# A change to a kernel

A Trainium2 kernel in Tile for eight cores. Each change is traced through the code before it is run; then its result is given, and at the end why.

## The inputs

From the reference program:

~~~python
kernel_name = 'mk_vit_tower_d1_tok_img1024_r4_126472'
~~~

The reference program's inputs, by name, type and shape, before any split over the cores:

~~~text
x: bfloat16 [16, 4, 128, 256]
L0_tok_w1: bfloat16 [32, 128]
L0_tok_b1: bfloat16 [32]
L0_tok_w2: bfloat16 [512, 32]
L0_tok_b2: bfloat16 [512]
L0_attn_Wq: bfloat16 [256, 256]
L0_attn_Wk: bfloat16 [256, 256]
L0_attn_Wv: bfloat16 [256, 256]
L0_attn_Wo: bfloat16 [256, 256]
L0_attn_rel_emb: bfloat16 [32, 16]
L0_ffn_Wg: bfloat16 [256, 8]
L0_ffn_bg: bfloat16 [8]
L0_ffn_W1: bfloat16 [8, 256, 1024]
L0_ffn_b1: bfloat16 [8, 1024]
L0_ffn_W2: bfloat16 [8, 1024, 256]
L0_ffn_b2: bfloat16 [8, 256]
~~~

## The kernel

This version passes the check below.

~~~python
import numpy as np
import ml_dtypes
import concourse.bass as bass
import concourse.tile as tile
from concourse import mybir
from concourse.libnrt import PhysicalAddress
from concourse.replica_groups import get_dma_mask_from_physical, logical_to_physical_core_id
BF = mybir.dt.bfloat16
F32 = mybir.dt.float32
ALU = mybir.AluOpType
ACT = mybir.ActivationFunctionType
AX = mybir.AxisListType
NB, G, C, D = 2, 4, 128, 256
NE, HID = 8, 1024
NS = 512
EPS_LN = 1e-5
EPS_MOE = 1e-12
def input_shard_spec():
    return {"x": (("core_a", "core_b", "hbm"), None, None, None)}
def _buckets():
    rel = np.arange(-127, 128)
    nb = 16
    out = (rel > 0).astype(np.int32) * nb
    a = np.abs(rel)
    rp = np.maximum(a, 1).astype(np.float32)
    large = 8 + (np.log(rp / np.float32(8)) / np.float32(np.log(128 / 8)) * np.float32(8)).astype(np.float32)
    large = np.minimum(np.floor(large + np.float32(1e-5)).astype(np.int32), nb - 1)
    return out + np.where(a < 8, a, large)
def _consts_a():
    ident = np.eye(128)
    oh = np.zeros((128, 256))
    oh[_buckets(), np.arange(255)] = 1.0
    return np.concatenate([ident, oh], 1).astype(ml_dtypes.bfloat16)
def _consts_b():
    p = np.arange(128)
    anti = np.eye(128)[::-1]
    tri = (p[:, None] < p[None, :]).astype(np.float64)
    iota = np.broadcast_to(np.arange(512)[None, :] - 256, (128, 512)).astype(np.float64)
    iota8 = np.broadcast_to(np.arange(8)[None, :], (128, 8)).astype(np.float64)
    ones = np.ones((128, 128))
    krow = np.where(p % 32 == 16, -1.0, 0.0)[:, None] * np.ones((1, 2))
    return np.concatenate([anti, tri, iota, ones, krow, iota8], 1).astype(ml_dtypes.bfloat16)
def kernel(tc, ins, outs):
    nc = tc.nc
    out = outs[0]
    cda = nc.inline_tensor(_consts_a(), name="kconsts_a")
    cdb = nc.inline_tensor(_consts_b(), name="kconsts_b")
    import contextlib
    with contextlib.ExitStack() as es:
        sb = es.enter_context(tc.sbuf_pool(name="sb", bufs=1))
        wk = es.enter_context(tc.sbuf_pool(name="wk", bufs=2))
        pacc = es.enter_context(tc.psum_pool(name="pacc", bufs=1))
        pp = es.enter_context(tc.psum_pool(name="pp", bufs=2))
        def ps(shape, dt=F32):
            return pp.tile(shape, dt, name="ps", tag="ps", bufs=2)
        def pq(shape, dt=F32):
            return pp.tile(shape, dt, name="pq", tag="pq", bufs=4)
        def warm(n):
            junk = pq([128, 512])
            for _ in range(n):
                nc.tensor.matmul(junk[:], lhsT=ident, rhs=xs[:, 0, 0:2, :].rearrange("p g d -> p (g d)"), start=True, stop=True, skip_group_check=True)
        xs = sb.tile([128, NB, G, D], BF, name="xs")
        csta = sb.tile([128, 384], BF, name="csta")
        cstb = sb.tile([128, 906], BF, name="cstb")
        w1r = sb.tile([32, 128], BF, name="w1r")
        w2r = sb.tile([128, 128], BF, name="w2r")
        b1c = sb.tile([32, 1], BF, name="b1c")
        b2g = sb.tile([128, 4], BF, name="b2g")
        rel = sb.tile([32, 16], BF, name="rel")
        wr = [sb.tile([128, 2, 256], BF, name=f"wr{i}") for i in range(4)]
        Hk = sb.tile([128, 16, 128], BF, name="Hk")
        W1 = [sb.tile([128, 2, HID], BF, name=f"W1_{e}") for e in range(NE)]
        W2 = [sb.tile([128, 8, D], BF, name=f"W2_{e}") for e in range(NE)]
        wg = sb.tile([128, 2, NE], BF, name="wg")
        bgb = sb.tile([128, NE], BF, name="bgb")
        fb1 = sb.tile([128, HID], BF, name="fb1")
        nc.vector.memset(fb1[:], 0.0)
        fb2 = sb.tile([8, D], BF, name="fb2")
        x = ins["x"]
        nc.sync.dma_start(out=csta[:], in_=cda[:, :])
        nc.gpsimd.dma_start(out=rel[:], in_=ins["L0_attn_rel_emb"][:, :])
        nc.scalar.dma_start(out=w1r[:], in_=ins["L0_tok_w1"][:, :])
        nc.sync.dma_start(out=xs[:].rearrange("c b g d -> c (b g) d"), in_=x[:, :, :, :].rearrange("b g c d -> c (b g) d"))
        nc.gpsimd.dma_start(out=w2r[:], in_=ins["L0_tok_w2"][:, :].rearrange("(c g) h -> c (g h)", g=4))
        nc.gpsimd.dma_start(out=b1c[:], in_=ins["L0_tok_b1"][:].unsqueeze(1))
        nc.gpsimd.dma_start(out=b2g[:], in_=ins["L0_tok_b2"][:].rearrange("(c g) -> c g", g=4))
        for i, n in enumerate(["Wq", "Wk", "Wv", "Wo"]):
            nc.sync.dma_start(out=wr[i][:], in_=ins["L0_attn_" + n][:, :].rearrange("(c p) d -> p c d", p=128))
        nc.sync.dma_start(out=cstb[:], in_=cdb[:, :])
        nc.sync.dma_start(out=wg[:], in_=ins["L0_ffn_Wg"][:, :].rearrange("(k p) e -> p k e", p=128))
        nc.sync.dma_start(out=bgb[:], in_=ins["L0_ffn_bg"][:].partition_broadcast(128))
        nc.sync.dma_start(out=fb1[0:8, :], in_=ins["L0_ffn_b1"][:, :])
        nc.sync.dma_start(out=fb2[:], in_=ins["L0_ffn_b2"][:, :])
        for e in range(NE):
            nc.sync.dma_start(out=W1[e][:], in_=ins["L0_ffn_W1"][e, :, :].rearrange("(k p) h -> p k h", p=128))
            nc.sync.dma_start(out=W2[e][:], in_=ins["L0_ffn_W2"][e, :, :].rearrange("(c p) d -> p c d", p=128))
        ident = csta[:, 0:128]
        oneh = csta[:, 128:384]
        anti = cstb[:, 0:128]
        tri = cstb[:, 128:256]
        iota = cstb[:, 256:768]
        onesb = cstb[:, 768:896]
        krow = cstb[:, 896:897]
        iota8 = cstb[:, 898:906]
        qkpad = [sb.tile([128, 2, 16, 32], BF, name=f"qkpad{i}") for i in range(2)]
        nc.gpsimd.memset(qkpad[0][:], 0.0)
        nc.gpsimd.memset(qkpad[1][:], 0.0)
        vaug = [sb.tile([128, 16, 17], BF, name=f"vaug{b}") for b in range(NB)]
        mpad = [sb.tile([128, 4, 128], BF, name=f"mpad{b}") for b in range(NB)]
        for b in range(NB):
            nc.gpsimd.memset(vaug[b][:], 1.0)
            nc.gpsimd.memset(mpad[b][:], 0.0)
        onef = sb.tile([128, 1], F32, name="onef")
        nc.vector.memset(onef[:], 1.0)
        ind8 = sb.tile([128, NE, 256], BF, name="ind8")
        nc.gpsimd.tensor_copy(ind8[:], ident[:, 0:8].unsqueeze(2).to_broadcast([128, NE, 256]))
        mhalf = sb.tile([128, 1], F32, name="mhalf")
        nc.vector.memset(mhalf[:], -0.5)
        ETY = mybir.EngineType
        es.enter_context(tc.manual_schedule(engines={ETY.PE, ETY.Activation, ETY.DVE, ETY.Pool}))
        hbs = [None] * 4
        tpws = [None] * 4
        def hankel(i, lo=0, hi=32):
            if lo == 0:
                hbs[i] = pq([128, 32, 16])
            for kk in range(lo, hi):
                k0 = 32 * i + kk
                nc.tensor.matmul(hbs[i][:, kk, :], lhsT=oneh[0:32, k0:k0 + 128], rhs=rel[:], start=(kk == 0), stop=True, skip_group_check=True)
        def hk_evac(i):
            nc.scalar.copy(Hk[:, :, 32 * i:32 * i + 32], hbs[i][:].rearrange("p k h -> p h k"))
        w1t = sb.tile([128, 32], BF, name="w1t")
        w2t = sb.tile([32, 4, 128], BF, name="w2t")
        wT = [qkpad[0], qkpad[1], sb.tile([128, 2, 256], BF, name="wTv"), sb.tile([128, 2, 256], BF, name="wTo")]
        def weight_t(i):
            tpw = (pq if i < 2 else ps)([128, 2, 256], BF)
            for dk in range(2):
                for ec in range(2):
                    nc.tensor.transpose(tpw[:, dk, ec * 128:(ec + 1) * 128], wr[i][:, ec, dk * 128:(dk + 1) * 128], ident)
            tpws[i] = tpw
        def wt_evac(i):
            tpw = tpws[i]
            if i < 2:
                dst = qkpad[i][:, :, :, 0:16]
                src = tpw[:].rearrange("p k (h c) -> p k h c", c=16)
                if i == 0:
                    nc.scalar.mul(dst, src, 0.25)
                else:
                    nc.scalar.copy(dst, src)
            else:
                nc.scalar.copy(wT[i][:], tpw[:])
        tp = ps([128, 32], BF)
        nc.tensor.transpose(tp[:], w1r[:], ident[:32, :32])
        nc.vector.tensor_copy(w1t[:], tp[:])
        hankel(0)
        hk_evac(0)
        hankel(1)
        hk_evac(1)
        aps = ps([128, NB, 32])
        for b in range(NB):
            for g in range(G):
                for dj in range(2):
                    nc.tensor.matmul(aps[:, b, :], lhsT=xs[:, b, g, dj * 128:(dj + 1) * 128], rhs=w1t[:],
                                     start=(g == 0 and dj == 0), stop=(g == G - 1 and dj == 1))
        asb = sb.tile([128, NB, 32], F32, name="asb")
        nc.vector.tensor_copy(asb[:], aps[:])
        weight_t(0)
        wt_evac(0)
        hps = ps([32, NB])
        for b in range(NB):
            nc.tensor.matmul(hps[:, b:b + 1], lhsT=asb[:, b, :], rhs=onef[:], start=True, stop=True)
        tp = ps([32, 4, 128], BF)
        for g in range(4):
            nc.tensor.transpose(tp[:, g, :], w2r[:, g * 32:(g + 1) * 32], ident)
        weight_t(1)
        hankel(2, 0, 8)
        pre = sb.tile([32, NB], F32, name="pre")
        nc.vector.tensor_scalar(pre[:], hps[:], 1.0 / D, b1c[:], ALU.mult, ALU.add)
        sq = sb.tile([32, NB], F32, name="sq")
        nc.vector.scalar_tensor_tensor(sq[:], pre[:], 0.044715, pre[:], ALU.mult, ALU.mult)
        nc.vector.scalar_tensor_tensor(sq[:], sq[:], 1.0, pre[:], ALU.add, ALU.mult)
        nc.vector.tensor_scalar(w2t[:], tp[:], 0.5, 0.0, ALU.mult, ALU.add)
        th = sb.tile([32, NB], F32, name="th")
        nc.scalar.activation(th[:], sq[:], ACT.Tanh, scale=0.7978845608028654)
        wt_evac(1)
        hh = sb.tile([32, NB], BF, name="hh")
        nc.vector.scalar_tensor_tensor(hh[:], th[:], 1.0, pre[:], ALU.add, ALU.mult)
        lps = ps([128, NB, G])
        for g in range(G):
            nc.tensor.matmul(lps[:, :, g], lhsT=w2t[:, g, :], rhs=hh[:], start=True, stop=True)
        hankel(2, 8, 32)
        lg = sb.tile([128, NB, G], F32, name="lg")
        nc.vector.tensor_tensor(lg[:], lps[:], b2g[:].unsqueeze(1).to_broadcast([128, NB, G]), ALU.add)
        mx = sb.tile([128, NB], F32, name="mx")
        nc.vector.tensor_reduce(mx[:], lg[:], AX.X, ALU.max, negate=True)
        ex = sb.tile([128, NB, G], F32, name="ex")
        sm = sb.tile([128, NB], F32, name="sm")
        for b in range(NB):
            nc.scalar.activation(ex[:, b, :], lg[:, b, :], ACT.Exp, bias=mx[:, b:b + 1], accum_out=sm[:, b:b + 1])
        rsm = sb.tile([128, NB], F32, name="rsm")
        hk_evac(2)
        hankel(3)
        hk_evac(3)
        diag = sb.tile([128, NB, G, 128], BF, name="diag")
        acc = [pacc.tile([128, D], F32, name=f"acc{b}")[:] for b in range(NB)]
        wts = sb.tile([128, NB, G], F32, name="wts")
        def gate(b, g, two):
            if two:
                nc.vector.tensor_scalar(diag[:, b, g, :], ident, ex[:, b, g:g + 1], rsm[:, b:b + 1], ALU.mult, ALU.mult)
            else:
                nc.vector.tensor_scalar(diag[:, b, g, :], ident, wts[:, b, g:g + 1], 0.0, ALU.mult, ALU.add)
            nc.tensor.matmul(acc[b], lhsT=diag[:, b, g, :], rhs=xs[:, b, g, :], start=(g == 0), stop=False,
                             skip_group_check=True)
        def gate_w(b):
            nc.vector.tensor_scalar(wts[:, b, :], ex[:, b, :], rsm[:, b:b + 1], 0.0, ALU.mult, ALU.add)
        nc.vector.reciprocal(rsm[:, 0:1], sm[:, 0:1])
        gate(0, 0, True)
        gate_w(0)
        gate(0, 1, True)
        nc.vector.reciprocal(rsm[:, 1:2], sm[:, 1:2])
        gate(0, 2, False)
        gate_w(1)
        gate(0, 3, False)
        for g in range(G):
            gate(1, g, False)
        weight_t(2)
        weight_t(3)
        wt_evac(2)
        wt_evac(3)
        sts = {}
        def bn(b, n):
            st = sb.tile([128, 6], F32, name=f"st{n}{b}")
            nc.vector.bn_stats(st[:], acc[b])
            sts[b, n] = st
        mvs, rss = {}, {}
        def aggregate(b, n):
            mv = sb.tile([128, 2], F32, name=f"mv{n}{b}")
            nc.vector.bn_aggr(mv[:], sts[b, n][:])
            mvs[b, n] = mv
        def rstd(b, n):
            rs = sb.tile([128, 1], F32, name=f"rs{n}{b}")
            nc.vector.tensor_scalar(rs[:], mvs[b, n][:, 1:2], EPS_LN, 0.0, ALU.add, ALU.add)
            nc.gpsimd.tensor_tensor(rs[:], rs[:], mhalf[:], ALU.pow)
            rss[b, n] = rs
        def normalize(b, n, dst):
            nc.vector.tensor_scalar(dst, acc[b], mvs[b, n][:, 0:1], rss[b, n][:], ALU.subtract, ALU.mult)
        hn2 = sb.tile([128, NB, D], BF, name="hn2")
        h2T = sb.tile([128, 2, NB, 128], BF, name="h2T")
        def both(shape, name, dt=BF):
            return [sb.tile(shape, dt, name=f"{name}{b}") for b in range(NB)]
        hn = both([128, D], "hn")
        hnT = both([128, 2, 128], "hnT")
        Qs = both([128, 4, 128], "Qs")
        Ks = both([128, 4, 128], "Ks")
        Ms = both([128, 4, 128], "Ms")
        P = both([128, 4, 4, 128], "P")
        rc = both([128, 16], "rc", F32)
        ctx = both([128, 16, 16], "ctx")
        ctxT = both([128, 2, 128], "ctxT")
        def transpose_h(b):
            tpx = ps([128, 2, 128], BF)
            for k in range(2):
                nc.tensor.transpose(tpx[:, k, :], hn[b][:, k * 128:(k + 1) * 128], ident)
            (nc.scalar.copy if b else nc.vector.tensor_copy)(hnT[b][:], tpx[:])
        def project(b):
            kps = ps([128, 4, 128])
            qps = ps([128, 4, 128])
            for dst, w in ((kps, wT[1]), (qps, wT[0])):
                for j in range(4):
                    for k in range(2):
                        nc.tensor.matmul(dst[:, j, :], lhsT=w[:, k, 4 * j:4 * j + 4, :].rearrange("p h c -> p (h c)"),
                                         rhs=hnT[b][:, k, :], start=(k == 0), stop=(k == 1))
            nc.scalar.activation(Ks[b][:], kps[:], ACT.Identity, bias=krow)
            (nc.scalar.copy if b else nc.vector.tensor_copy)(Qs[b][:], qps[:])
        def values(b):
            vps = (pq if b else ps)([128, 16, 16])
            for k in range(2):
                nc.tensor.matmul(vps[:].rearrange("p h c -> p (h c)"), lhsT=hnT[b][:, k, :], rhs=wT[2][:, k, :], start=(k == 0), stop=(k == 1))
            (nc.vector.tensor_copy if b else nc.scalar.copy)(vaug[b][:, :, 0:16], vps[:])
        def bias_in(S, half, n):
            nc.tensor.matmul(S[n][:], lhsT=anti, rhs=Hk[:, 2 * half + n:16:4, :], start=True, stop=False, skip_group_check=True)
        def scores_a(half):
            S = [pq([128, 4, 128]) for _ in range(2)]
            for n in range(2):
                bias_in(S, half, n)
            return S
        def scores_b(b, half, S):
            for j in range(4):
                for n in range(len(S)):
                    i = 2 * half + n
                    r = slice(32 * i, 32 * i + 32)
                    nc.tensor.matmul(S[n][:, j, :], lhsT=Qs[b][r, j, :], rhs=Ks[b][r, j, :], start=False, stop=True, skip_group_check=True)
            for n in range(len(S)):
                i = 2 * half + n
                nc.vector.tensor_reduce(mpad[b][:, :, 32 * i + 16], S[n][:], AX.X, ALU.max)
        def maxes(b):
            mps = (pq if b else ps)([128, 4, 128])
            if b == 0:
                nc.tensor.matmul(mps[:], lhsT=ident, rhs=Qs[b][:], start=True, stop=False, skip_group_check=True)
            for j in range(4):
                nc.tensor.matmul(mps[:, j, :], lhsT=mpad[b][:, j, :], rhs=ident, start=(b == 1 and j == 0), stop=True, skip_group_check=True)
            if b == 0:
                nc.scalar.copy(Ms[b][:], mps[:])
            else:
                nc.vector.tensor_tensor(Ms[b][:], mps[:], Qs[b][:], ALU.add)
        def probs_a(half, pool):
            T = [pool([128, 4, 128]) for _ in range(2)]
            for n in range(2):
                i = 2 * half + n
                for j in range(4):
                    nc.tensor.matmul(T[n][:, j, :], lhsT=Hk[:, 4 * j + i, :], rhs=anti, start=(j == 0), stop=False, skip_group_check=True)
            return T
        def probs_b(b, half, T):
            for j in range(4):
                for n in range(2):
                    i = 2 * half + n
                    r = slice(32 * i, 32 * i + 32)
                    nc.tensor.matmul(T[n][:, j, :], lhsT=Ks[b][r, j, :], rhs=Ms[b][r, j, :], start=False, stop=True, skip_group_check=True)
            for n in range(2):
                nc.scalar.activation(P[b][:, 2 * half + n, :, :], T[n][:], ACT.Exp)
        cxs = [None] * NB
        def context(b):
            cx = pq([128, 16, 17])
            for i in range(4):
                for j in range(4):
                    h = 4 * j + i
                    nc.tensor.matmul(cx[:, h, :], lhsT=P[b][:, i, j, :], rhs=vaug[b][:, h, :], start=(i == 0 and j == 0), stop=True, skip_group_check=True)
            cxs[b] = cx
        def context_n(b):
            cx = cxs[b]
            nc.vector.reciprocal(rc[b][:], cx[:, :, 16])
            nc.vector.tensor_tensor(ctx[b][:], cx[:, :, 0:16], rc[b][:].unsqueeze(2).to_broadcast([128, 16, 16]), ALU.mult)
        def context_t(b):
            ctxf = ctx[b][:].rearrange("p h c -> p (h c)")
            tpc = pq([128, 2, 128], BF)
            for k in range(2):
                nc.tensor.transpose(tpc[:, k, :], ctxf[:, k * 128:(k + 1) * 128], ident)
            nc.scalar.copy(ctxT[b][:], tpc[:])
        def project_out(b):
            for k in range(2):
                nc.tensor.matmul(acc[b], lhsT=ctxT[b][:, k, :], rhs=wT[3][:, k, :], start=False, stop=False, skip_group_check=True)
        hc = both([128, D], "hc")
        def transpose_h2(b):
            src = hc[b][:]
            tpx = ps([128, 2, 128], BF)
            for k in range(2):
                nc.tensor.transpose(tpx[:, k, :], src[:, k * 128:(k + 1) * 128], ident)
            nc.scalar.copy(h2T[:, :, b, :], tpx[:])
        bn(0, 1)
        aggregate(0, 1)
        rstd(0, 1)
        bn(1, 1)
        aggregate(1, 1)
        normalize(0, 1, hn[0][:])
        rstd(1, 1)
        A = [pq([128, 4, 128]) for _ in range(2)]
        bias_in(A, 0, 0)
        transpose_h(0)
        bias_in(A, 0, 1)
        normalize(1, 1, hn[1][:])
        project(0)
        B = scores_a(1)
        transpose_h(1)
        scores_b(0, 0, A + B)
        project(1)
        A = scores_a(0)
        scores_b(1, 0, A)
        values(0)
        B = scores_a(1)
        maxes(0)
        scores_b(1, 1, B)
        A = probs_a(0, ps)
        probs_b(0, 0, A)
        B = probs_a(1, pq)
        maxes(1)
        probs_b(0, 1, B)
        values(1)
        A = probs_a(0, ps)
        probs_b(1, 0, A)
        B = probs_a(1, pq)
        probs_b(1, 1, B)
        context(0)
        context_n(0)
        warm(1)
        context(1)
        warm(1)
        context_t(0)
        context_n(1)
        project_out(0)
        warm(1)
        bn(0, 2)
        context_t(1)
        project_out(1)
        aggregate(0, 2)
        nm0 = sb.tile([128, 1], F32, name="nm0")
        nc.vector.tensor_scalar(nm0[:], mvs[0, 2][:, 0:1], -1.0, 0.0, ALU.mult, ALU.add)
        nc.scalar.activation(hc[0][:], acc[0], ACT.Identity, bias=nm0[:])
        rstd(0, 2)
        bn(1, 2)
        aggregate(1, 2)
        nc.vector.tensor_scalar(hc[1][:], acc[1], mvs[1, 2][:, 0:1], 0.0, ALU.subtract, ALU.add)
        rstd(1, 2)
        warm(2)
        transpose_h2(0)
        b2t = sb.tile([128, 2, NE], F32, name="b2t")
        tpb = ps([128, 2, NE], BF)
        for dj in range(2):
            nc.tensor.transpose(tpb[:, dj, :], fb2[:, dj * 128:(dj + 1) * 128], ident[:8, :8])
        warm(1)
        gl = sb.tile([128, NB, NE], F32, name="gl")
        top = sb.tile([128, NB, 8], F32, name="top")
        idx = sb.tile([128, NB, 8], mybir.dt.uint32, name="idx")
        eq = sb.tile([128, NB, 2, NE], BF, name="eq")
        lt = sb.tile([128, NB, 2, NE], BF, name="lt")
        i8 = iota8.unsqueeze(1).to_broadcast([128, 2, NE])
        gpss = [None] * NB
        def router(b):
            gpss[b] = ps([128, NE])
            for k in range(2):
                nc.tensor.matmul(gpss[b][:], lhsT=h2T[:, k, b, :], rhs=wg[:, k, :], start=(k == 0), stop=(k == 1))
        def logits(b):
            nc.vector.scalar_tensor_tensor(gl[:, b, :], gpss[b][:], rss[b, 2][:], bgb[:], ALU.mult, ALU.add)
        def top8(b):
            nc.vector.max(top[:, b, :], gl[:, b, :])
        def top_idx(b):
            nc.vector.max_index(idx[:, b, :], top[:, b, :], gl[:, b, :])
        def choices(b, dst, op):
            ib = idx[:, b, 0:2].unsqueeze(2).to_broadcast([128, 2, NE])
            nc.vector.tensor_tensor(dst[:, b, :, :], i8, ib, op)
        rps = {}
        def ranks(b):
            if b == 0:
                rps[0] = pq([128, NB, NE])
                rps[1] = pq([1, 2, NE])
            pps, cps = rps[0], rps[1]
            for bb in range(NB):
                mm = [(onesb, lt[:, b, r, :]) for r in range(2)]
                if bb == b:
                    mm += [(tri, eq[:, b, r, :]) for r in range(2)]
                elif bb > b:
                    mm += [(onesb, eq[:, b, r, :]) for r in range(2)]
                for n, (l, r_) in enumerate(mm):
                    nc.tensor.matmul(pps[:, bb, :], lhsT=l, rhs=r_, start=(b == 0 and bb == 0 and n == 0), stop=(b == 1 and n == len(mm) - 1), skip_group_check=True)
            for v, src in enumerate((eq, lt)):
                for r in range(2):
                    nc.tensor.matmul(cps[:, v, :], lhsT=onesb[:, 0:1], rhs=src[:, b, r, :], start=(b == 0 and v == 0 and r == 0), stop=(b == 1 and r == 1), skip_group_check=True)
        router(0)
        nc.scalar.copy(b2t[:], tpb[:])
        transpose_h2(1)
        warm(1)
        router(1)
        logits(0)
        top8(0)
        logits(1)
        top_idx(0)
        top8(1)
        choices(0, eq, ALU.is_equal)
        top_idx(1)
        choices(0, lt, ALU.is_gt)
        choices(1, eq, ALU.is_equal)
        choices(1, lt, ALU.is_gt)
        for b in range(NB):
            nc.scalar.activation(hn2[:, b, :], hc[b][:], ACT.Copy, scale=rss[b, 2][:])
        warm(2)
        ranks(0)
        ranks(1)
        pps, cps = rps[0], rps[1]
        ge = sb.tile([128, NB, NE], F32, name="ge")
        nc.vector.tensor_tensor(ge[:], top[:], top[:, :, 0:1].to_broadcast([128, NB, NE]), ALU.subtract)
        nc.scalar.activation(ge[:], ge[:], ACT.Exp)
        gpre = sb.tile([128, 1], F32, name="gpre")
        nc.scalar.activation(gpre[:], ge[:, 0, 0:1], ACT.Gelu)
        warm(2)
        sall = sb.tile([128, NB], F32, name="sall")
        ssel = sb.tile([128, NB], F32, name="ssel")
        pm = sb.tile([128, NB, 2, NE], F32, name="pm")
        for b in range(NB):
            nc.vector.scalar_tensor_tensor(pm[:, b, :, :], pps[:, b, :].unsqueeze(1).to_broadcast([128, 2, NE]), -256.0, eq[:, b, :, :], ALU.add, ALU.mult)
        pos = sb.tile([128, NB, 2], F32, name="pos")
        nc.vector.tensor_reduce(pos[:], pm[:], AX.X, ALU.add)
        E = sb.tile([128, NB, 2, NS], BF, name="E")
        for hf in range(2):
            cs = slice(256 * hf, 256 * hf + 256)
            for b in range(NB):
                for r in range(2):
                    nc.vector.tensor_scalar(E[:, b, r, cs], iota[:, cs], pos[:, b, r:r + 1], 0.0, ALU.is_equal, ALU.add)
        cnt = sb.tile([1, 2, NE], mybir.dt.int32, name="cnt")
        nc.vector.tensor_scalar(cnt[:, 0, :], cps[:, 0, :], 1.0, 0.0, ALU.max, ALU.add)
        nc.vector.tensor_copy(cnt[:, 1, :], cps[:, 1, :])
        nc.vector.tensor_reduce(sall[:], ge[:], AX.X, ALU.add)
        nc.vector.tensor_reduce(ssel[:], ge[:, :, 0:2], AX.X, ALU.add)
        nc.vector.scalar_tensor_tensor(ssel[:], sall[:], EPS_MOE, ssel[:], ALU.mult, ALU.max)
        nc.vector.reciprocal(ssel[:], ssel[:])
        gt = sb.tile([128, NB, 2], F32, name="gt")
        nc.vector.tensor_tensor(gt[:], ge[:, :, 0:2], ssel[:].unsqueeze(2).to_broadcast([128, NB, 2]), ALU.mult)
        hts = [None] * NE
        why = "counts and offsets of 512 choices"
        def loads(eng, v, e0, e1, lo, hi):
            _, vals = nc.values_load_multi_w_load_instructions(
                cnt[:, v, e0:e1], engines=[eng], min_val=lo, max_val=hi, skip_runtime_bounds_check_because=why)
            return list(vals)
        xgs = [None] * NE
        offs = [0] * NE
        pregs = [nc.tensor.shape_register(e) for e in range(NE)]
        aregs = [nc.scalar.shape_register(e) for e in range(NE)]
        vregs = [nc.vector.shape_register(e) for e in range(NE)]
        def shapes(eng, ety, regs, two):
            for e0 in (0, 4):
                v = loads(ety, 0, e0, e0 + 4, 1, 256)
                eng.move_shape(regs[e0:e0 + 4], [((1, n), (256, 2)) if two else ((1, n),) for n in v])
        shapes(nc.scalar, ETY.Activation, aregs, True)
        offs[1:8] = loads(ETY.DVE, 1, 1, 8, 0, NS)
        xsrt = sb.tile([128, 2, NS + 256], BF, name="xsrt")
        nc.gpsimd.memset(xsrt[:, :, NS:], 0.0)
        ysrt = sb.tile([128, 2, NS + 256], BF, name="ysrt")
        yts = [sb.tile([128, 2, 256], BF, name=f"yt{i}") for i in range(2)]
        for yt in yts:
            nc.gpsimd.memset(yt[:], 0.0)
        for hf in range(2):
            xp = ps([128, 2, 256])
            cs = slice(256 * hf, 256 * hf + 256)
            for k in range(2):
                for n in range(4):
                    nc.tensor.matmul(xp[:, k, :], lhsT=hn2[:, n // 2, k * 128:(k + 1) * 128], rhs=E[:, n // 2, n % 2, cs], start=(n == 0), stop=(n == 3))
            nc.scalar.copy(xsrt[:, 0, cs], xp[:, 0, :])
            nc.vector.tensor_copy(xsrt[:, 1, cs], xp[:, 1, :])
            if hf == 0:
                shapes(nc.vector, ETY.DVE, vregs, False)
                dg = sb.tile([128, NB, 2, 128], BF, name="dg")
                for b in range(NB):
                    for r in range(2):
                        nc.vector.tensor_scalar(dg[:, b, r, :], ident, gt[:, b, r:r + 1], 0.0, ALU.mult, ALU.add)
        def prep(e):
            if e == 0:
                xgs[e] = xsrt[:, :, 0:256]
            else:
                xg = wk.tile([128, 2, 256], BF, name="xg", bufs=4)
                nc.vector.tensor_copy(xg[:], xsrt[:, :, bass.ds(offs[e], 256)])
                xgs[e] = xg[:]
        def up(e):
            ht = wk.tile([128, 8, 256], BF, name="ht", bufs=2)
            for c2 in range(4):
                hp = pq([128, 2, 256])
                for cc in range(2):
                    c = 2 * c2 + cc
                    o = hp[:, cc, :].shape_from_register(pregs[e])
                    nc.tensor.matmul(o, lhsT=fb1[:, c * 128:(c + 1) * 128], rhs=ind8[:, e, :].shape_from_register(pregs[e]), start=True, stop=False)
                    for k in range(2):
                        nc.tensor.matmul(o, lhsT=W1[e][:, k, c * 128:(c + 1) * 128], rhs=xgs[e][:, k, :].shape_from_register(pregs[e]), start=False, stop=(k == 1))
                nc.scalar.activation(ht[:, 2 * c2:2 * c2 + 2, :].shape_from_register(aregs[e]), hp[:].shape_from_register(aregs[e]), ACT.Gelu)
            hts[e] = ht
        def down(e):
            yp = ps([128, 2, 256])
            for dj in range(2):
                for c in range(8):
                    nc.tensor.matmul(yp[:, dj, :].shape_from_register(pregs[e]), lhsT=W2[e][:, c, dj * 128:(dj + 1) * 128],
                                     rhs=hts[e][:, c, :].shape_from_register(pregs[e]), start=(c == 0), stop=(c == 7))
            yt = yts[e % 2]
            for dj in range(2):
                nc.vector.tensor_scalar(yt[:, dj, :].shape_from_register(vregs[e]), yp[:, dj, :].shape_from_register(vregs[e]), b2t[:, dj, e:e + 1], 0.0, ALU.add, ALU.add)
            if e == 0:
                nc.vector.tensor_copy(ysrt[:, :, 0:256], yt[:])
            else:
                nc.vector.tensor_copy(ysrt[:, :, bass.ds(offs[e], 256)], yt[:])
        GT = sb.tile([128, NB, 4, 128], BF, name="GT")
        def gates():
            for b in range(NB):
                gp = ps([128, 4, 128])
                for t in range(4):
                    for r in range(2):
                        nc.tensor.matmul(gp[:, t, :], lhsT=E[:, b, r, t * 128:(t + 1) * 128], rhs=dg[:, b, r, :], start=(r == 0), stop=(r == 1))
                nc.scalar.copy(GT[:, b, :, :], gp[:])
        if True:
            shapes(nc.tensor, ETY.PE, pregs, False)
            prep(0)
            prep(1)
            prep(2)
            up(0)
            for e in range(NE):
                if e + 3 < NE:
                    prep(e + 3)
                if e + 1 < NE:
                    up(e + 1)
                if e == 1:
                    gates()
                down(e)
        ys = []
        for t in range(4):
            tp = pq([128, D], BF)
            for dj in range(2):
                nc.tensor.transpose(tp[:, dj * 128:(dj + 1) * 128], ysrt[:, dj, t * 128:(t + 1) * 128], ident)
            y = sb.tile([128, D], BF, name=f"y{t}")
            if t % 2 == 0:
                nc.vector.tensor_copy(y[:], tp[:])
            else:
                nc.scalar.copy(y[:], tp[:])
            ys.append(y)
        for b in range(NB):
            for t in range(4):
                nc.tensor.matmul(acc[b], lhsT=GT[:, b, t, :], rhs=ys[t][:], start=False, stop=(t == 3), skip_group_check=True)
        mine = [sb.tile([128, D], BF, name=f"mine{b}") for b in range(NB)]
        every = [sb.tile([128, 8, D], BF, name=f"every{b}") for b in range(NB)]
        nc.vector.tensor_copy(mine[0][:], acc[0])
        nc.scalar.copy(mine[1][:], acc[1])
        ov = out[:, :, :].rearrange("(r b) p d -> b p r d", b=NB)
        with tc.collective(replica_groups=[list(range(8))], shared_outs=[ev[:] for ev in every], sems=2 * NB) as cc:
            for arm in tc.SwitchCoreId([ETY.Pool, ETY.SP, ETY.Activation], n=512):
                rank = arm.logical % 8
                root = PhysicalAddress.from_phys(logical_to_physical_core_id(arm.logical - rank, arm.node_id_4), node_id=arm.node_id_4)
                if rank:
                    mask = get_dma_mask_from_physical(arm.pa.phys, root.phys)
                    for b in range(NB):
                        cc.remote_dma(every[b][:, rank, :], mine[b][:], remote_sem=cc.sems[2 * b + rank // 4],
                                      pid=root.pnc, routing_id=root.rid, dma_engine_mask=mask)
                else:
                    cc.wait_entry_barrier(synchronizes=[ev[:] for ev in every])
                    engs = [nc.sync, nc.scalar]
                    for b in range(NB):
                        engs[b].dma_start(out=ov[b, :, 0, :], in_=mine[b][:])
                    for b in range(NB):
                        for k in range(2):
                            grp = range(4 * k + (k == 0), 4 * k + 4)
                            inc = 0
                            for r in grp:
                                peer = logical_to_physical_core_id(arm.logical + r, arm.node_id_4)
                                inc += get_dma_mask_from_physical(peer, arm.pa.phys).bit_count()
                            cc.wait_inc(cc.sems[2 * b + k], inc, acquire=[every[b][:, grp[0]:grp[-1] + 1, :]])
                    for b in range(NB):
                        for k in range(2):
                            grp = range(4 * k + (k == 0), 4 * k + 4)
                            engs[k].dma_start(out=ov[b, :, grp[0]:grp[-1] + 1, :], in_=every[b][:, grp[0]:grp[-1] + 1, :])
~~~

## The check

Each version is built for the chip and then run in the instruction-level simulator with its race detector on. The run must end, and the outputs must be finite and agree with the reference within bounds. A version can fail by a data race, a semaphore race, a deadlock, NaN or inf, wrong values, a read of memory that it has not written, or a refusal by the build. The simulator fills memory that was never written with NaN and refuses most reads of bytes that still belong to an earlier tile. Tile gives a tile its slot at its first write; tiles of one tag take their slots in the order in which the code first writes them, while other ready work may be reordered; a deadlock over slots is found when the kernel is built. The race detector takes semaphore waits and drains, with what follows from them, as order. Queue order serves between TensorE's matmuls and transposes, except in the row-tile case below; on another engine it does not order a compute instruction's write after an earlier compute instruction's read, whatever the distance. It also counts as data races, when nothing orders them, two engines on one PSUM bank and 32-partition quadrant, reads included; two matmuls from different row tiles of one tiling mode into one bank and quadrant; and two Pool instructions in which different Q7 cores both read or both write the same 16 partitions, the cores being counted from each operand's start partition. A wait on an engine's compute instruction covers its earlier compute instructions. Most reads of SBUF or PSUM bytes last written under another tensor's name are refused, padding included.

## Change 1, to the kernel above

~~~diff
--- before.py
+++ after.py
@@ -105,10 +105,10 @@
         qkpad = [sb.tile([128, 2, 16, 32], BF, name=f"qkpad{i}") for i in range(2)]
         nc.gpsimd.memset(qkpad[0][:], 0.0)
         nc.gpsimd.memset(qkpad[1][:], 0.0)
-        vaug = [sb.tile([128, 16, 17], BF, name=f"vaug{b}") for b in range(NB)]
+        vaug = sb.tile([128, NB, 16, 17], BF, name="vaug")
+        nc.gpsimd.memset(vaug[:], 1.0)
         mpad = [sb.tile([128, 4, 128], BF, name=f"mpad{b}") for b in range(NB)]
         for b in range(NB):
-            nc.gpsimd.memset(vaug[b][:], 1.0)
             nc.gpsimd.memset(mpad[b][:], 0.0)
         onef = sb.tile([128, 1], F32, name="onef")
         nc.vector.memset(onef[:], 1.0)
@@ -212,26 +212,11 @@
                              skip_group_check=True)
         def gate_w(b):
             nc.vector.tensor_scalar(wts[:, b, :], ex[:, b, :], rsm[:, b:b + 1], 0.0, ALU.mult, ALU.add)
-        nc.vector.reciprocal(rsm[:, 0:1], sm[:, 0:1])
-        gate(0, 0, True)
-        gate_w(0)
-        gate(0, 1, True)
-        nc.vector.reciprocal(rsm[:, 1:2], sm[:, 1:2])
-        gate(0, 2, False)
-        gate_w(1)
-        gate(0, 3, False)
-        for g in range(G):
-            gate(1, g, False)
-        weight_t(2)
-        weight_t(3)
-        wt_evac(2)
-        wt_evac(3)
-        sts = {}
+        sts, mvs, rss = {}, {}, {}
         def bn(b, n):
             st = sb.tile([128, 6], F32, name=f"st{n}{b}")
             nc.vector.bn_stats(st[:], acc[b])
             sts[b, n] = st
-        mvs, rss = {}, {}
         def aggregate(b, n):
             mv = sb.tile([128, 2], F32, name=f"mv{n}{b}")
             nc.vector.bn_aggr(mv[:], sts[b, n][:])
@@ -241,6 +226,22 @@
             nc.vector.tensor_scalar(rs[:], mvs[b, n][:, 1:2], EPS_LN, 0.0, ALU.add, ALU.add)
             nc.gpsimd.tensor_tensor(rs[:], rs[:], mhalf[:], ALU.pow)
             rss[b, n] = rs
+        nc.vector.reciprocal(rsm[:, 0:1], sm[:, 0:1])
+        for g in range(G):
+            gate(0, g, True)
+        nc.vector.reciprocal(rsm[:, 1:2], sm[:, 1:2])
+        gate_w(1)
+        gate(1, 0, False)
+        bn(0, 1)
+        gate(1, 1, False)
+        aggregate(0, 1)
+        gate(1, 2, False)
+        rstd(0, 1)
+        gate(1, 3, False)
+        weight_t(2)
+        weight_t(3)
+        wt_evac(2)
+        wt_evac(3)
         def normalize(b, n, dst):
             nc.vector.tensor_scalar(dst, acc[b], mvs[b, n][:, 0:1], rss[b, n][:], ALU.subtract, ALU.mult)
         hn2 = sb.tile([128, NB, D], BF, name="hn2")
@@ -271,11 +272,12 @@
                                          rhs=hnT[b][:, k, :], start=(k == 0), stop=(k == 1))
             nc.scalar.activation(Ks[b][:], kps[:], ACT.Identity, bias=krow)
             (nc.scalar.copy if b else nc.vector.tensor_copy)(Qs[b][:], qps[:])
-        def values(b):
-            vps = (pq if b else ps)([128, 16, 16])
-            for k in range(2):
-                nc.tensor.matmul(vps[:].rearrange("p h c -> p (h c)"), lhsT=hnT[b][:, k, :], rhs=wT[2][:, k, :], start=(k == 0), stop=(k == 1))
-            (nc.vector.tensor_copy if b else nc.scalar.copy)(vaug[b][:, :, 0:16], vps[:])
+        def values():
+            vps = pq([128, NB, 16, 16])
+            for b in range(NB):
+                for k in range(2):
+                    nc.tensor.matmul(vps[:, b, :, :].rearrange("p h c -> p (h c)"), lhsT=hnT[b][:, k, :], rhs=wT[2][:, k, :], start=(k == 0), stop=(k == 1))
+            nc.vector.tensor_copy(vaug[:, :, :, 0:16], vps[:])
         def bias_in(S, half, n):
             nc.tensor.matmul(S[n][:], lhsT=anti, rhs=Hk[:, 2 * half + n:16:4, :], start=True, stop=False, skip_group_check=True)
         def scores_a(half):
@@ -323,7 +325,7 @@
             for i in range(4):
                 for j in range(4):
                     h = 4 * j + i
-                    nc.tensor.matmul(cx[:, h, :], lhsT=P[b][:, i, j, :], rhs=vaug[b][:, h, :], start=(i == 0 and j == 0), stop=True, skip_group_check=True)
+                    nc.tensor.matmul(cx[:, h, :], lhsT=P[b][:, i, j, :], rhs=vaug[:, b, h, :], start=(i == 0 and j == 0), stop=True, skip_group_check=True)
             cxs[b] = cx
         def context_n(b):
             cx = cxs[b]
@@ -345,12 +347,9 @@
             for k in range(2):
                 nc.tensor.transpose(tpx[:, k, :], src[:, k * 128:(k + 1) * 128], ident)
             nc.scalar.copy(h2T[:, :, b, :], tpx[:])
-        bn(0, 1)
-        aggregate(0, 1)
-        rstd(0, 1)
+        normalize(0, 1, hn[0][:])
         bn(1, 1)
         aggregate(1, 1)
-        normalize(0, 1, hn[0][:])
         rstd(1, 1)
         A = [pq([128, 4, 128]) for _ in range(2)]
         bias_in(A, 0, 0)
@@ -364,17 +363,16 @@
         project(1)
         A = scores_a(0)
         scores_b(1, 0, A)
-        values(0)
         B = scores_a(1)
+        scores_b(1, 1, B)
         maxes(0)
-        scores_b(1, 1, B)
         A = probs_a(0, ps)
         probs_b(0, 0, A)
         B = probs_a(1, pq)
         maxes(1)
         probs_b(0, 1, B)
-        values(1)
         A = probs_a(0, ps)
+        values()
         probs_b(1, 0, A)
         B = probs_a(1, pq)
         probs_b(1, 1, B)
@@ -385,10 +383,10 @@
         warm(1)
         context_t(0)
         context_n(1)
+        warm(1)
+        context_t(1)
         project_out(0)
-        warm(1)
         bn(0, 2)
-        context_t(1)
         project_out(1)
         aggregate(0, 2)
         nm0 = sb.tile([128, 1], F32, name="nm0")
@@ -448,20 +446,18 @@
         transpose_h2(1)
         warm(1)
         router(1)
-        logits(0)
-        top8(0)
-        logits(1)
-        top_idx(0)
-        top8(1)
-        choices(0, eq, ALU.is_equal)
-        top_idx(1)
-        choices(0, lt, ALU.is_gt)
-        choices(1, eq, ALU.is_equal)
-        choices(1, lt, ALU.is_gt)
+        for b in range(NB):
+            logits(b)
+            top8(b)
+            top_idx(b)
+            choices(b, eq, ALU.is_equal)
+            choices(b, lt, ALU.is_gt)
+            if b == 0:
+                warm(1)
+                ranks(0)
+                warm(2)
         for b in range(NB):
             nc.scalar.activation(hn2[:, b, :], hc[b][:], ACT.Copy, scale=rss[b, 2][:])
-        warm(2)
-        ranks(0)
         ranks(1)
         pps, cps = rps[0], rps[1]
         ge = sb.tile([128, NB, NE], F32, name="ge")
@@ -469,7 +465,7 @@
         nc.scalar.activation(ge[:], ge[:], ACT.Exp)
         gpre = sb.tile([128, 1], F32, name="gpre")
         nc.scalar.activation(gpre[:], ge[:, 0, 0:1], ACT.Gelu)
-        warm(2)
+        warm(3)
         sall = sb.tile([128, NB], F32, name="sall")
         ssel = sb.tile([128, NB], F32, name="ssel")
         pm = sb.tile([128, NB, 2, NE], F32, name="pm")
~~~

### Trace

1. The hunks, in order.
 - `vaug` becomes one tile `[128, NB, 16, 17]` with one Pool memset.
 - The gate block moves below the `bn`/`aggregate`/`rstd` definitions. All four b=0 gates take the two-scalar form, `gate_w(0)` goes, and `bn(0, 1)`, `aggregate(0, 1)`, `rstd(0, 1)` sit between the b=1 gates.
 - `values()` handles both batches in one `pq` tile `[128, NB, 16, 16]`, evacuated by one VectorE copy.
 - `context` indexes `vaug[:, b, h, :]`.
 - `normalize(0, 1, ...)` leads the attention part.
 - `scores_b(1, 1, B)` moves before `maxes(0)`, and `values()` follows the second `probs_a(0, ps)`.
 - `context_t(1)` moves before `project_out(0)`, with a `warm(1)` in front.
 - The router choices run batch by batch, with `warm(1)`, `ranks(0)`, `warm(2)` inside; a later `warm(2)` becomes `warm(3)`.

2. `vaug` bytes and names. Per partition it takes 2·16·17·2 = 1088 bytes, against two tiles of 544, so space barely moves. `nc.gpsimd.memset(vaug[:], 1.0)` writes every element, column 16 included. The copy rewrites columns 0..15, and `context` reads 0..16. Old uses `vaug[b]` were in the memset, `values` and `context`, and all three are edited. Every byte has a writer under the new name.

3. Gates. For b=0, `gate(0, g, True)` reads `ex[:, 0, g:g+1]` and `rsm[:, 0:1]`, the latter written by `reciprocal(rsm[:, 0:1], ...)` just ahead. Both pointer scalars are F32, and the Trainium skill's Vector engine page asks that two such scalars share a dtype. `wts[:, 0, :]` now has no writer; is it read? `gate(..., False)` appears only with b=1, and `gate_w(1)` precedes `gate(1, 0, False)`, after the second reciprocal. The unwritten half is never read.

4. Does `bn(0, 1)` race with PE? It reads `acc[0]` after `gate(0, 3)`, the last gate matmul into it; Tile places the wait on that matmul. The concurrent `gate(1, 0)` writes `acc[1]`, a `pacc` tile with its own name, padded to its own bank. A VectorE read and a TensorE write on different banks do not collide. The next writer of `acc[0]` is `project_out(0)`, after `normalize(0, 1)`, tracked as a write after read. Two fp32 accumulators of 256 columns, one per bank, also mean that `start=True` of `gate(1, 0)` clears no bit of `acc[0]`.

5. `rstd(0, 1)` creates `rs10`, writes it on VectorE, then Pool raises it in place with `mhalf` (memset much earlier). `normalize(0, 1)` reads it afterwards. Each is a cross-engine dependence on a tile, which Tile fences. The dicts `sts, mvs, rss` are bound before any call, and `bn(0, 1)` is called once only, so names do not repeat.

6. `values()` in PSUM. `[128, 2, 16, 16]` fp32 is 512 values, 2048 bytes: exactly one bank. The order is b=0 k=0 (start), k=1, then b=1 k=0 (start), k=1. Could the second `start` damage b=0? By the PSUM page, `first_mm` clears bits over the bank, not data; b=0's sum is already complete and gets no more matmuls. Its columns 0..255 stay, and b=1 fills 256..511. The copy follows all four. Its source is contiguous; its destination steps are 272, 17 and 1, three free dimensions starting at element-aligned bf16 addresses. VectorE may read PSUM and write SBUF.

7. Inputs of `values()`: `hnT[0]`, `hnT[1]` are written in `transpose_h` and never overwritten (bufs=1 with distinct names). `wT[2]` comes from `wt_evac(2)`. `context(0)` is later than `values()` in code, so both halves of `vaug` are ready by dependence.

8. Slots of `pq` (4), run by hand from the b=1 scores. `A` takes s0, s1; `scores_b(1, 0, A)` ends with the VectorE reductions that release them. `B` takes s2, s3 and is released by `scores_b(1, 1, B)`. `probs_a(1, pq)` takes s0, s1. `maxes(1)` takes s2. The exps of `probs_b(0, 1, B)` release s0, s1. `values()` takes s3. The second `probs_a(1, pq)` (two tiles), `cx` of b=0 and the junk tile take the four slots freed by those exps, the `Ms[1]` add and the `vaug` copy. Never more than four are live in code order, and each release is issued by an instruction earlier in code. With each of the four engines running in code order, no cycle forms.

9. Slots of `ps` (2): `kps`, `qps` of `project(1)`, then `mps` of `maxes(0)`, then two for `probs_a(0, ps)`. The second of these needs `mps` freed by `nc.scalar.copy(Ms[b][:], mps[:])`, already issued. The exps of `probs_b(0, 0, A)` free both before the next `probs_a(0, ps)`. Does `values()` between that allocation and `probs_b(1, 0, A)` ask for a third? It now takes `pq`, so no.

10. Row tiles. `scores_b` and `probs_b` matmuls take 32-partition row tiles i, each writing its own `S[n]`/`T[n]` bank. On reuse of a bank there is a reader (a reduction or exp) whose completion the next writer awaits, so tiles of different i are separated by semaphores. `vps`, junk and `cx` use all 128 rows. The reorder of `scores_b(1, 1, B)` and `maxes(0)` gives no bank to two row tiles. `maxes(0)` reads `mpad[0]`, complete since `scores_b(0, 0, A + B)`, and `maxes(1)` comes after both b=1 halves.

11. Context tail. PE order: context(0), junk, context(1), junk, `context_t(0)`, junk, `context_t(1)`, `project_out(0)`, `project_out(1)`. `context_t(1)` needs `ctx[1]` from `context_n(1)`, which VectorE has before `bn(0, 2)`. `bn(0, 2)` waits on `project_out(0)`, which waits on ACT's `ctxT[0]` copy. Nothing waits on something later in code. `bn(0, 2)` may overlap `project_out(1)`: `acc[0]` against `acc[1]`, separate banks.

12. Router. In trip b=0 VectorE does `logits`, `top8`, `top_idx`, `choices` into `eq[:, 0]`, `lt[:, 0]`; PE then does junk and `ranks(0)`. In trip b=1 VectorE writes `eq[:, 1]`, `lt[:, 1]`, while `ranks(0)` reads only index 0: disjoint bytes. `gpss[1]` stays in its `ps` slot until `logits(1)`; no `ps` tile is first written between, the next being `xp`.

13. Does `warm(2)` between `ranks(0)` and `ranks(1)` break accumulation? `pps` and `cps` hold two `pq` banks and junk another; its `start` clears only its own bank's bits. `pps` has one start, at (b, bb, n) = (0, 0, 0); column block bb=1 finds clear bits and overwrites, and `ranks(1)` adds. `cps` behaves likewise. `warm(3)` is one more tile, three live at most. `up(0)` asks for slots after the `pm` and `cnt` reads.

14. Weighing: every moved read has its writer earlier, the slot counts close, and values are computed as before. The riskiest new access is the second `start` in the shared `vps` bank, closed by the k=1 matmul of b=0 preceding it and by bits, not data, being cleared. No fault was found; the forecast is that the version passes.

Verdict before the run: it passes the check (chance of passing: 95 in 100).

### Result

The version passed the check.

## Why change 1 passed

A near version read memory that it had not written, or went out of bounds:

~~~text
concourse.bass_interp.WorkerFailure: Worker process crashed during simulation: 1 (exit code 1), 2 (exit code 1), 3 (exit code 1), 4 (exit code 1), 5 (exit code 1), 6 (exit code 1), 7 (exit code 1), 8 (exit code 1)
Worker 1 raised RuntimeError: Attempt to read data for sbuf tensor lt_763 (id: 103) accessed memory that's uninitialized
(The other workers' errors are in this exception's `raised`, and on stderr.)
~~~

From that version to this one:

~~~diff
--- before.py
+++ after.py
@@ -447,7 +447,4 @@
         warm(1)
         router(1)
-        warm(1)
-        ranks(0)
-        warm(2)
         for b in range(NB):
             logits(b)
@@ -456,4 +453,8 @@
             choices(b, eq, ALU.is_equal)
             choices(b, lt, ALU.is_gt)
+            if b == 0:
+                warm(1)
+                ranks(0)
+                warm(2)
         for b in range(NB):
             nc.scalar.activation(hn2[:, b, :], hc[b][:], ACT.Copy, scale=rss[b, 2][:])
~~~

The place that the near version broke is the interleaved router. `ranks(0)` now sits between the two batches' choices, and its matmuls take `lt[:, b, r, :]` and `eq[:, b, r, :]` as operands.

Here it runs inside `if b == 0:`, after `choices(b, eq, ALU.is_equal)` and `choices(b, lt, ALU.is_gt)` of the same trip. Both tiles' index 0 therefore has a writer before the read, and Tile makes the matmul wait for it. For every `bb`, `ranks(0)` indexes `b`, so it touches nothing that trip 1 writes.

The near version called `ranks(0)` before the loop. No earlier write existed to depend on, so PE read bytes that nothing had filled. The message names `lt_763`, and the code explains why `lt` comes first: `mm` begins with `(onesb, lt[:, b, r, :])`, ahead of any `eq` operand.

The deciding rule is the checker's: a matmul's read of memory that was never written is refused. Tile tracks dependencies from accesses already traced; it does not move a read behind a write that comes later in the code.

The trace in hindsight. The forecast was right. Step 12 holds the deciding order: VectorE fills `eq[:, 0]` and `lt[:, 0]`, and "PE then does junk and `ranks(0)`"; it also notes that `ranks(0)` reads index 0 alone. Step 14 ranked the shared `vps` bank as riskiest instead; the near run shows that the placement of `ranks(0)` was a point that could fail, though the `vps` argument itself holds. The pass settles, for the build and the simulator, that the slots of steps 8 and 9 do not deadlock and that the accumulation across `warm(2)` in step 13 comes out right; it does not show which slot each tile took. The chip was not run.

To carry over. When a consumer call is hoisted into or ahead of a producer loop, check that the exact index it reads is written earlier in code order; Tile adds waits for writes already traced, not for later ones.
